# A change to a kernel

A Trainium2 kernel in Tile for eight cores. Each change is traced through the code before it is run; then its result is given, and at the end why.

## The inputs

From the reference program:

~~~python
kernel_name = 'mk_xattn_ffn_d1_seqx_r4_1a51a3'
~~~

The reference program's inputs, by name, type and shape, before any split over the cores:

~~~text
x: bfloat16 [4, 512, 512]
ctx_2048: bfloat16 [4, 512, 512]
L0_xattn_Wh: bfloat16 [4, 128, 128]
L0_xattn_wg_w: bfloat16 [512, 512]
L0_xattn_wo_w: bfloat16 [512, 512]
L0_xattn_gn_gamma: bfloat16 [512]
L0_xattn_gn_beta: bfloat16 [512]
L0_ffn_Wg: bfloat16 [16, 512]
L0_ffn_W1: bfloat16 [16, 352, 512]
L0_ffn_W3: bfloat16 [16, 352, 512]
L0_ffn_W2: bfloat16 [16, 512, 352]
L0_ffn_Ws1: bfloat16 [704, 512]
L0_ffn_Ws3: bfloat16 [704, 512]
L0_ffn_Ws2: bfloat16 [512, 704]
~~~

## The kernel

This version passes the check below.

~~~python
import numpy as np
import ml_dtypes
from contextlib import ExitStack
import concourse.bass as bass
from concourse import mybir
from concourse.masks import make_identity
BF = mybir.dt.bfloat16
F32 = mybir.dt.float32
I32 = mybir.dt.int32
ALU = mybir.AluOpType
ACT = mybir.ActivationFunctionType
AX = mybir.AxisListType
ORDERED = {mybir.EngineType.PE, mybir.EngineType.DVE, mybir.EngineType.Activation, mybir.EngineType.Pool}
GROUPS = [list(range(8))]
H, HD, S, D, NB = 4, 128, 512, 512, 4
CAP = 64
LOW = 54
LN_EPS = 1e-5
GN_EPS = 1e-3
CH = (0, 128, 224)
SCH = (0, 128, 256, 384, 512, 576)
def input_shard_spec():
    e = ("core_a", "core_b", "hbm")
    return {
        "x": (None, e, None),
    }
def decay_table():
    gam = 1.0 - 2.0 ** (-5.0 - np.arange(H, dtype=np.float64))
    idx = np.arange(S, dtype=np.float64)
    expo = idx[None, :] - idx[:, None]
    dm = np.where(expo[None] <= 0, gam[:, None, None] ** np.minimum(expo, 0)[None], 0.0)
    dm = dm / np.sqrt(dm.sum(-1))[:, None, :] / np.sqrt(HD)
    t = dm.reshape(H, 8, 32, 2, 4, 128).transpose(1, 5, 0, 4, 3, 2)
    t = np.ascontiguousarray(t).reshape(8, 128, H * 4 * 64)
    odd = np.broadcast_to((np.arange(8) % 2)[:, None, None], (8, 128, 2)) ^ np.array([0, 1])
    return np.concatenate([t, odd], axis=2).astype(ml_dtypes.bfloat16)
def kernel(tc, ins, outs):
    with ExitStack() as es:
        es.enter_context(tc.manual_schedule(engines=ORDERED))
        body(tc, ins, outs[0], es)
def body(tc, ins, out, es):
    nc = tc.nc
    V, A, G, T, SP = nc.vector, nc.scalar, nc.gpsimd, nc.tensor, nc.sync
    mtab = nc.inline_tensor(decay_table(), name="decay_table")
    cp = es.enter_context(tc.sbuf_pool(name="const", bufs=1))
    bg = es.enter_context(tc.sbuf_pool(name="big", bufs=2))
    wk = es.enter_context(tc.sbuf_pool(name="work", bufs=2))
    pp = es.enter_context(tc.psum_pool(name="psum", bufs=7))
    att = ExitStack()
    ap = att.enter_context(tc.sbuf_pool(name="attn", bufs=1))
    pw = es.enter_context(tc.psum_pool(name="psumw", bufs=1))
    def ps(shape, dt=F32):
        return pp.tile(shape, dt, name="ps", tag="ps")
    epst = cp.tile([128, 2], F32, name="epst")
    V.memset(epst[:, 0:1], LN_EPS)
    V.memset(epst[:, 1:2], GN_EPS)
    wz = cp.tile([128, 512], BF, name="wz")
    V.memset(wz[:], 0.0)
    def ps1(shape, dt=F32):
        return pw.tile(shape, dt, name="ps1", tag="ps1")
    def warm(n):
        p = ps1([128, 512])
        for _ in range(n):
            T.matmul(p[:], lhsT=wz[:, 0:128], rhs=wz[:], start=True, stop=True)
    x_sb = ap.tile([128, 2, D], BF, name="x_sb")
    SP.dma_start(out=x_sb[:], in_=ins["x"][:].rearrange("b (s a) d -> (b s) a d", a=2))
    whT = ap.tile([128, H * HD], BF, name="whT")
    A.dma_start_transpose(out=whT[:], in_=ins["L0_xattn_Wh"][:].rearrange("h d e -> (h d) e"))
    A.preload_act_table_set("natural_log_exp_and_others")
    gb = ap.tile([8, 128], BF, name="gb")
    A.dma_start(out=gb[0:4, :], in_=ins["L0_xattn_gn_gamma"][:].rearrange("(k p) -> k p", p=128))
    A.dma_start(out=gb[4:8, :], in_=ins["L0_xattn_gn_beta"][:].rearrange("(k p) -> k p", p=128))
    ctx = bg.tile([128, NB, 4, D], BF, name="ctx", tag="big")
    for b in range(NB):
        for c0, c1 in (((0, D),) if b < NB - 1 else ((0, D // 2), (D // 2, D))):
            SP.dma_start(out=ctx[:, b, :, c0:c1], in_=ins["ctx_2048"][b, :, c0:c1].rearrange("(j p) d -> p j d", p=128))
    pid = SP.partition_id()
    mtp = ap.tile([128, H * 4 * 64 + 2], BF, name="mtp")
    SP.dma_start(out=mtp[:], in_=mtab[bass.ds(pid, 1)].rearrange("a p f -> (a p) f"))
    mt = mtp[:, 0:H * 256].rearrange("p (h j s) -> p h j s", h=H, j=4)
    wg = ap.tile([128, 4, D], BF, name="wg")
    SP.dma_start(out=wg[:], in_=ins["L0_xattn_wg_w"][:].rearrange("(k p) n -> p k n", p=128))
    wo = ap.tile([128, 4, D], BF, name="wo")
    SP.dma_start(out=wo[:], in_=ins["L0_xattn_wo_w"][:].rearrange("(k p) n -> p k n", p=128))
    wgT = cp.tile([128, 4, 16], BF, name="wgT")
    SP.dma_start_transpose(out=wgT[:], in_=ins["L0_ffn_Wg"][:])
    ws1T = cp.tile([128, 4, 704], BF, name="ws1T")
    ws3T = cp.tile([128, 4, 704], BF, name="ws3T")
    ws2T = cp.tile([128, 6, D], BF, name="ws2T")
    SP.dma_start_transpose(out=ws1T[:], in_=ins["L0_ffn_Ws1"][:])
    SP.dma_start_transpose(out=ws3T[:], in_=ins["L0_ffn_Ws3"][:])
    SP.dma_start_transpose(out=ws2T[:, 0:5], in_=ins["L0_ffn_Ws2"][:, 0:640])
    SP.dma_start_transpose(out=ws2T[:, 5], in_=ins["L0_ffn_Ws2"][:, 576:704])
    w1T = cp.tile([128, 4, 704], BF, name="w1T")
    w3T = cp.tile([128, 4, 704], BF, name="w3T")
    w2T = cp.tile([128, 3, 2 * D], BF, name="w2T")
    for w, n in ((w1T, "L0_ffn_W1"), (w3T, "L0_ffn_W3")):
        SP.dma_start_transpose(out=w[:], in_=ins[n][bass.ds(pid * 2, 2)].rearrange("e i d -> (e i) d"))
    ys = [cp.tile([128, 1, 8, D], BF, name="ys0"), cp.tile([128, 2, 8, D // 2], BF, name="ys1")]
    ident = cp.tile([128, 128], BF, name="ident")
    make_identity(nc, ident[:])
    less = ap.tile([128, 128], BF, name="less")
    G.memset(less[:], -1.0 / D)
    tri = cp.tile([128, 128], BF, name="tri")
    G.memset(tri[:], 1.0)
    G.affine_select(out=tri[:], in_=tri[:], compare_op=ALU.is_gt, fill=0.0, base=0,
                    pattern=[[1, 128]], channel_multiplier=-1)
    G.affine_select(out=tri[:], in_=tri[:], compare_op=ALU.not_equal, fill=-128.0, base=0,
                    pattern=[[1, 128]], channel_multiplier=-1)
    avg = cp.tile([128, 128], BF, name="avg")
    G.memset(avg[:], 1.0 / D)
    slot = cp.tile([128, CAP, 16], BF, name="slot")
    G.iota(slot[:], pattern=[[1, CAP], [0, 16]], base=-128, channel_multiplier=0, allow_small_or_imprecise_dtypes=True)
    hT = {(a, e): cp.tile([128, 3, 512], BF, name=f"hT{a}{e}") for a in range(2) for e in range(2)}
    for h in hT.values():
        G.memset(h[:].rearrange("p c (r s) -> p c r s", s=CAP)[:, :, :, LOW:], 0.0)
    mhalf = cp.tile([128, 1], F32, name="mhalf")
    G.memset(mhalf[:], -0.5)
    euler = cp.tile([128, 16], F32, name="euler")
    G.memset(euler[:], float(np.e))
    gm8 = cp.tile([128, 2, 8], F32, name="gm8")
    V.memset(gm8[:], -3e38)
    def rstd_of(dst, var, eps):
        A.activation(dst, var, ACT.Ln, bias=epst[:, eps:eps + 1])
        A.activation(dst, dst, ACT.Exp, scale=-0.5)
    def moments(src):
        st = wk.tile([128, 6], F32, name="st")
        V.bn_stats(st[:], src)
        mv = wk.tile([128, 2], F32, name="mv")
        V.bn_aggr(mv[:], st[:])
        return mv
    def rstd(mv):
        rs = wk.tile([128, 1], F32, name="rs")
        rstd_of(rs[:], mv[:, 1:2], 0)
        return rs
    warm(6)
    xn = ap.tile([128, 2, D], BF, name="xn")
    mvs = [moments(x_sb[:, a]) for a in range(2)]
    rss = [rstd(mv) for mv in mvs]
    for a in range(2):
        V.tensor_scalar(xn[:, a], x_sb[:, a], mvs[a][:, 0:1], rss[a][:], ALU.subtract, ALU.mult)
    whd = lambda h: whT[:, h * 128:(h + 1) * 128]
    gm = ap.tile([128, H, 128], BF, name="gm")
    wbar = ap.tile([128, H, 128], BF, name="wbar")
    wc = ap.tile([128, H, 128], BF, name="wc")
    p = ps([128, H, 128])
    for h in range(H):
        T.matmul(p[:, h], lhsT=whd(h), rhs=whd(h), start=True, stop=True)
    A.copy(gm[:], p[:])
    p = ps([128, H, 128])
    p2 = ps([128, H, 128])
    for h in range(H):
        T.matmul(p[:, h], lhsT=whd(h), rhs=less[:], start=True, stop=True)
        T.matmul(p2[:, h], lhsT=whd(h), rhs=ident[:], start=True, stop=False)
        T.matmul(p2[:, h], lhsT=whd(h), rhs=less[:], start=False, stop=True)
    A.copy(wbar[:], p[:])
    A.copy(wc[:], p2[:])
    xnT = ap.tile([128, 4, 256], BF, name="xnT")
    pt = ps([128, 4, 2, 128], BF)
    def flip_x(a):
        for k in range(4):
            T.transpose(pt[:, k, a], xn[:, a, k * 128:(k + 1) * 128], ident[:])
    ctxT = bg.tile([128, NB, H, S], BF, name="ctxT", tag="big")
    def flip_ctx(b, hh):
        p = ps([128, 2, 4, 128], BF)
        for h in range(2):
            for j in range(4):
                c0 = (2 * hh + h) * 128
                T.transpose(p[:, h, j], ctx[:, b, j, c0:c0 + 128], ident[:])
        dst = ctxT[:, b, 2 * hh:2 * hh + 2].rearrange("p h t -> p (h t)")
        src = p[:].rearrange("p h j t -> p (h j t)")
        if hh == 0 or b == NB - 1:
            V.tensor_copy(dst, src)
        else:
            A.copy(dst, src)
    qT = ap.tile([128, H, 256], BF, name="qT")
    wT = ap.tile([128, 2, 4, 128], BF, name="wT")
    wG = ap.tile([128, 2, 4, 128], BF, name="wG")
    wB = ap.tile([128, 2, 4, 128], BF, name="wB")
    gbT = ap.tile([128, 8], BF, name="gbT")
    def gn(i, ks):
        n = ks.stop - ks.start
        return gbT[:, 4 * i + ks.start:4 * i + ks.stop].unsqueeze(2).broadcast_to([128, n, 128])
    def queries(hh):
        p = ps([128, 2, 256])
        for h in range(2):
            T.matmul(p[:, h], lhsT=gm[:, 2 * hh + h], rhs=xnT[:, 2 * hh + h], start=True, stop=True)
        A.copy(qT[:, 2 * hh:2 * hh + 2], p[:])
    pg = {}
    def gate(a, i):
        pg[a, i] = ps([128, 2, 128])
        for g in range(2):
            for k in range(4):
                c0 = (2 * i + g) * 128
                T.matmul(pg[a, i][:, g], lhsT=wg[:, k, c0:c0 + 128], rhs=xnT[:, k, a * 128:(a + 1) * 128],
                         start=k == 0, stop=k == 3)
    def gate_fold(a, i):
        ks = slice(2 * i, 2 * i + 2)
        for j, t in enumerate((wG, wB)):
            V.scalar_tensor_tensor(t[:, a, ks], pg[a, i][:], 0.0, gn(j, ks), ALU.max, ALU.mult)
    def gate_relu(a, i):
        A.activation(wT[:, a, 2 * i:2 * i + 2], pg[a, i][:], ACT.Relu)
    def fold_gate(a, i):
        ks = slice(2 * i, 2 * i + 2)
        G.tensor_tensor(wG[:, a, ks], wT[:, a, ks], gn(0, ks), ALU.mult)
        G.tensor_tensor(wB[:, a, ks], wT[:, a, ks], gn(1, ks), ALU.mult)
    at = ap.tile([128, H, 4, 64], BF, name="at")
    uT = ap.tile([128, H, 256], BF, name="uT")
    def scores(h):
        p = ps([128, 4, 64])
        for b in range(NB):
            for j in range(4):
                T.matmul(p[:, j], lhsT=ctxT[:, b, h, j * 128:(j + 1) * 128],
                         rhs=qT[:, h].rearrange("p (a t) -> p a t", a=2)[:, :, b * 32:(b + 1) * 32],
                         start=b == 0 and j == 0, stop=b == 3 and j == 3, skip_group_check=True)
        tm = wk.tile([128, 4, 64], BF, name="tm")
        A.activation(tm[:], p[:], ACT.Abs)
        tb = wk.tile([128, 4, 64], BF, name="tb")
        V.tensor_tensor(tb[:], tm[:], mt[:, h], ALU.mult)
        V.tensor_scalar(at[:, h], tb[:], 1.0, None, ALU.max)
    def mix(h):
        p = ps([128, 2, 128])
        for b in range(NB):
            for j in range(4):
                T.matmul(p[:, :, b * 32:(b + 1) * 32], lhsT=ctx[:, b, j, h * 128:(h + 1) * 128], rhs=at[:, h, j],
                         start=j == 0, stop=j == 3)
        A.copy(uT[:, h], p[:].rearrange("p a t -> p (a t)"))
    def project(h, a):
        for g in range(H):
            T.matmul(po[a][:, g], lhsT=wc[:, h] if g == h else wbar[:, h], rhs=uT[:, h, a * 128:(a + 1) * 128],
                     start=h == 0 and g == 0, stop=h == 3 and g == 3, skip_group_check=True)
    px = [ps([128, D]), None]
    def start_residual(a):
        T.matmul(px[a][:], lhsT=ident[:], rhs=x_sb[:, a], start=True, stop=False)
    flip_x(0)
    flip_x(1)
    V.tensor_copy(xnT[:], pt[:].rearrange("p k a t -> p k (a t)"))
    for b in range(NB):
        for hh in range(2):
            flip_ctx(b, hh)
        if b == 0:
            queries(0)
            queries(1)
    for h in range(H):
        scores(h)
    pgb = ps([128, 8], BF)
    T.transpose(pgb[:], gb[:], ident[0:8, 0:8])
    V.tensor_copy(gbT[:], pgb[:])
    po = [None, None]
    gate(0, 0)
    gate(0, 1)
    mix(0)
    gate_fold(0, 0)
    mix(1)
    gate_fold(0, 1)
    mix(2)
    po[0] = ps([128, H, 128])
    project(0, 0)
    mix(3)
    project(1, 0)
    project(2, 0)
    project(3, 0)
    t1 = ap.tile([128, 2, 4, 128], BF, name="t1")
    zT = ap.tile([128, 2, 4, 128], BF, name="zT")
    rv = ap.tile([128, 2, 128], F32, name="rv")
    rb = ap.tile([128, 2, 128], BF, name="rb")
    half = lambda t, a: t[:, :, a * 128:(a + 1) * 128]
    sq = [wk.tile([128, H, 128], BF, name="sq") for _ in range(2)]
    def squares(a, i):
        A.activation(sq[a][:, 2 * i:2 * i + 2], po[a][:, 2 * i:2 * i + 2], ACT.Square)
    def gated(a, i):
        ks = slice(2 * i, 2 * i + 2)
        V.tensor_tensor(t1[:, a, ks], po[a][:, ks], wG[:, a, ks], ALU.mult)
    def variance(a):
        pv = ps([128, 128])
        for g in range(H):
            T.matmul(pv[:], lhsT=avg[:], rhs=sq[a][:, g], start=g == 0, stop=g == 3)
        A.activation(rv[:, a], pv[:], ACT.Ln, bias=epst[:, 1:2])
        A.activation(rb[:, a], rv[:, a], ACT.Exp, scale=-0.5)
    def scaled(a, i):
        ks = slice(2 * i, 2 * i + 2)
        V.tensor_tensor(zT[:, a, ks], t1[:, a, ks], rb[:, a].unsqueeze(1).broadcast_to([128, 2, 128]), ALU.mult)
    def add_shift(a, i):
        ks = slice(2 * i, 2 * i + 2)
        V.tensor_tensor(zT[:, a, ks], zT[:, a, ks], wB[:, a, ks], ALU.add)
    def shift(a):
        for k in range(4):
            T.matmul(px[a][:], lhsT=wB[:, a, k], rhs=wo[:, k], start=False, stop=False)
    def residual(a, i):
        for k in (2 * i, 2 * i + 1):
            T.matmul(px[a][:], lhsT=zT[:, a, k], rhs=wo[:, k], start=False, stop=k == 3)
    for i in range(2):
        squares(0, i)
    gate(1, 0)
    for i in range(2):
        gated(0, i)
    gate_relu(1, 0)
    fold_gate(1, 0)
    start_residual(0)
    variance(0)
    gate(1, 1)
    gate_relu(1, 1)
    fold_gate(1, 1)
    po[1] = ps([128, H, 128])
    for h in range(H):
        project(h, 1)
    px[1] = ps([128, D])
    for i in range(2):
            squares(1, i)
    for i in range(2):
        scaled(0, i)
    for i in range(2):
        add_shift(0, i)
        residual(0, i)
    gated(1, 0)
    variance(1)
    start_residual(1)
    shift(1)
    oddf = cp.tile([128, 2], F32, name="oddf")
    G.tensor_copy(oddf[:], mtp[:, H * 256:H * 256 + 2])
    wgP = cp.tile([128, 4, 8, 2], BF, name="wgP")
    wgt = cp.tile([128, 4, 8, 2], BF, name="wgt")
    wg4 = wgT[:].rearrange("p k (s e) -> p k s e", e=2)
    G.tensor_scalar(wgt[:], wg4, oddf[:, 1:2], None, ALU.mult)
    for e in range(2):
        G.tensor_scalar(wgP[:, :, :, e], wg4[:, :, :, 1 - e], oddf[:, 0:1], None, ALU.mult)
    G.tensor_tensor(wgP[:], wgP[:], wgt[:], ALU.add)
    G.memset(ws2T[0:64, 5], 0.0)
    ws13 = cp.tile([128, 4, 128], BF, name="ws13")
    for w, wt in enumerate((ws1T, ws3T)):
        G.tensor_copy(ws13[:, :, 64 * w:64 * w + 64], wt[:, :, 640:704])
    xn2 = cp.tile([128, 2, D], BF, name="xn2")
    x1 = cp.tile([128, 2, D], F32, name="x1")
    xn2T = cp.tile([128, 4, 256], BF, name="xn2T")
    cw = cp.tile([128, 2, 16], BF, name="cw")
    f = cp.tile([128, 2, 16], BF, name="f")
    rk = cp.tile([128, 2, 16], BF, name="rk")
    rt = lambda n, w: wk.tile([128, w], F32, name=n)
    ex, mk, mx = ([rt(n + str(a), w) for a in range(2)] for n, w in (("ex", 16), ("mk", 16), ("mx", 1)))
    def flip_tokens(a, copy, ks=range(4), later=False):
        p = ps([128, len(ks), 128], BF)
        for i, k in enumerate(ks):
            T.transpose(p[:, i], xn2[:, a, k * 128:(k + 1) * 128], ident[:])
        done = lambda: copy(half(xn2T, a)[:, ks[0]:ks[-1] + 1], p[:])
        return done if later else done()
    def logits(a):
        pl = ps1([128, 16]) if a == 0 else ps([128, 16])
        logits_part(pl, a, range(4))
        return pl
    def logits_part(pl, a, ks):
        for k in ks:
            T.matmul(pl[:], lhsT=xn2T[:, k, a * 128:(a + 1) * 128], rhs=wgP[:, k].rearrange("p s e -> p (s e)"),
                     start=k == 0, stop=k == 3)
    def route_groups(a, between=()):
        lg = pl[a][:].rearrange("p (g e) -> p g e", g=4)
        between = iter(between)
        V.tensor_reduce(gm8[:, a, 0:4], lg, AX.X, ALU.max)
        next(between, lambda: None)()
        g8 = rt("g8", 8)
        V.max(g8[:], gm8[:, a])
        next(between, lambda: None)()
        out_ = rt("out_", 4)
        V.tensor_scalar(out_[:], gm8[:, a, 0:4], g8[:, 1:2], -1e30, ALU.is_lt, ALU.mult)
        next(between, lambda: None)()
        V.tensor_tensor(mk[a][:].rearrange("p (g e) -> p g e", g=4), lg,
                        out_[:].unsqueeze(2).broadcast_to([128, 4, 4]), ALU.add)
        next(between, lambda: None)()
    def route_experts(a):
        m8 = rt("m8", 8)
        V.max(m8[:], mk[a][:])
        V.tensor_scalar(f[:, a], mk[a][:], m8[:, 3:4], None, ALU.is_ge)
    def top_logit(a):
        V.tensor_reduce(mx[a][:], pl[a][:], AX.X, ALU.max)
    def below_top(a):
        V.tensor_scalar(ex[a][:], pl[a][:], mx[a][:], None, ALU.subtract)
    def exponentials(a):
        G.tensor_tensor(ex[a][:], euler[:], ex[a][:], ALU.pow)
    def weights(a):
        sm = rt("sm", 1)
        V.tensor_reduce(sm[:], ex[a][:], AX.X, ALU.add)
        rc = rt("rc", 1)
        V.reciprocal(rc[:], sm[:])
        V.scalar_tensor_tensor(cw[:, a], ex[a][:], rc[:], f[:, a], ALU.mult, ALU.mult)
    hs = cp.tile([128, 6, 256], BF, name="hs")
    G.memset(hs[0:64, 5, 128:256], 0.0)
    def shared_up(a, i, cs=(0, 1), inside=lambda: None):
        p = ps([128, 2, 2, 128])
        for w, wt in enumerate((ws1T, ws3T)):
            for c in cs:
                c0 = SCH[2 * i + c]
                if (w, c) == (1, 1):
                    inside()
                alone = i == 2 and cs == (1,)
                if alone and w == 1:
                    continue
                for k in range(4):
                    T.matmul(p[:, w, c], lhsT=ws13[:, k] if alone else wt[:, k, c0:c0 + 128],
                             rhs=half(xn2T, a)[:, k], start=k == 0, stop=k == 3)
        return a, i, p, cs
    def first_products():
        pl = ps1([128, 16])
        p = ps([128, 2, 2, 128])
        def part(w, c, ks):
            for k in ks:
                T.matmul(p[:, w, c], lhsT=(ws1T, ws3T)[w][:, k, SCH[c]:SCH[c] + 128], rhs=half(xn2T, 0)[:, k],
                         start=(w, c, k) == (0, 0, 0), stop=(w, c, k) == (1, 1, 3), skip_group_check=True)
        logits_part(pl, 0, (0, 1))
        part(0, 0, (0, 1))
        part(0, 1, (0, 1))
        logits_part(pl, 0, (2, 3))
        part(0, 0, (2, 3))
        part(0, 1, (2, 3))
        part(1, 0, range(4))
        part(1, 1, range(4))
        return pl, (0, 0, p, (0, 1))
    def shared_act(a, i, p, cs):
        sl = wk.tile([128, 2, 128], BF, name="sl")
        if i == 2 and cs == (1,):
            A.activation(sl[64:128, 1], p[0:64, 0, 1], ACT.Silu)
            V.tensor_tensor(half(hs, a)[64:128, 5], sl[64:128, 1], p[64:128, 0, 1], ALU.mult)
        else:
            c = slice(cs[0], cs[-1] + 1)
            A.activation(sl[:, c], p[:, 0, c], ACT.Silu)
            V.tensor_tensor(half(hs, a)[:, 2 * i + cs[0]:2 * i + cs[-1] + 1], sl[:, c], p[:, 1, c], ALU.mult)
    def shared_part(a, c, cols=slice(0, D)):
        return half(hs, a)[:, c], ws2T[:, c, cols]
    def shared_down(a):
        p = ps([128, D])
        for c in range(6):
            l, r = shared_part(a, c)
            T.matmul(p[:], lhsT=l, rhs=r, start=c == 0, stop=c == 5)
        V.tensor_tensor(x1[:, a], p[:], x1[:, a], ALU.add)
    over = cp.tile([128, 6], I32, name="over")
    flag = cp.tile([128, 5], BF, name="flag")
    high = cp.tile([128, 2, 2], F32, name="high")
    any_ = cp.tile([128, 1], F32, name="any")
    def count_over():
        p = ps([128, 2, 16])
        T.matmul(p[:], lhsT=avg[:], rhs=f[:], start=True, stop=True)
        top = wk.tile([128, 1], F32, name="top")
        V.tensor_reduce(top[:], p[:], AX.XY, ALU.max)
        V.tensor_scalar(flag[:, 4:5], top[:], (CAP + 0.5) / D, None, ALU.is_gt)
    def count_high():
        for a in range(2):
            first = xr[a][:].rearrange("p r k (e c) -> p e (r k) c", e=2)[:, :, :, LOW]
            V.tensor_reduce(high[:, a], first, AX.X, ALU.max, apply_absolute_value=True)
        V.tensor_scalar(flag[:, 0:4], high[:].rearrange("p a e -> p (a e)"), 0.0, None, ALU.is_gt)
    def load_flags():
        p = ps([128, 5])
        T.matmul(p[:], lhsT=avg[:], rhs=flag[:], start=True, stop=True)
        V.tensor_scalar(over[:, 0:5], p[:], 0.0, None, ALU.is_gt)
        V.tensor_reduce(any_[:], p[:], AX.X, ALU.max)
        V.tensor_scalar(over[:, 5:6], any_[:], 0.0, None, ALU.is_gt)
    def up_high(a, e):
        n = 8 * (CAP - LOW)
        p = ps1([128, 2, 3, n])
        for w, wt in enumerate((w1T, w3T)):
            for c in range(3):
                c0 = e * 352 + CH[c]
                for k in range(4):
                    T.matmul(p[:, w, c].rearrange("p (j q c) -> p j q c", q=2, c=CAP - LOW), lhsT=wt[:, k, c0:c0 + 128],
                             rhs=picked(a, e, k, LOW, CAP), start=k == 0, stop=k == 3)
        sl = fb.tile([128, 3, n], BF, name="slh")
        A.activation(sl[:], p[:, 0], ACT.Silu)
        V.tensor_tensor(hT[a, e][:].rearrange("p c (r s) -> p c r s", s=CAP)[:, :, :, LOW:],
                        sl[:].rearrange("p c (r s) -> p c r s", r=8),
                        p[:, 1].rearrange("p c (r s) -> p c r s", r=8), ALU.mult)
    def serve_rest():
        load = lambda i: nc.values_load(over[0:1, i:i + 1], min_val=0, max_val=1)
        n = load(5)
        with tc.If(n > 0, preferred_fallthrough_block=False):
            for i, (a, e) in enumerate(hT):
                m = load(i)
                with tc.If(m > 0):
                    up_high(a, e)
            serve_over(load(4))
    def serve_over(n):
        with tc.If(n > 0):
            wres = cp.tile([128, 2, 8, 2], F32, name="wres")
            V.scalar_tensor_tensor(wres[:].rearrange("p a s e -> p a (s e)"), rk[:], float(CAP - 128), cw[:],
                                   ALU.is_ge, ALU.mult)
            wex = cp.tile([128, 2, 8, 2], F32, name="wex")
            V.tensor_scalar(wex[:], wres[:], oddf[:, 1:2], None, ALU.mult)
            for e in range(2):
                V.scalar_tensor_tensor(wex[:, :, :, e], wres[:, :, :, 1 - e], oddf[:, 0:1], wex[:, :, :, e],
                                       ALU.mult, ALU.add)
            wcol = wex[:].rearrange("p a s e -> p a (s e)")
            with tc.For_i(0, 16, 1) as i:
                wT13 = []
                for n_, nm in (("L0_ffn_W1", "n1"), ("L0_ffn_W3", "n3")):
                    nat = fb.tile([128, 3, D], BF, name="nat", tag="nat")
                    for c in range(3):
                        SP.dma_start(out=nat[:, c], in_=ins[n_][bass.ds(i, 1), CH[c]:CH[c] + 128]
                                     .rearrange("e i d -> (e i) d"))
                    wt = fb.tile([128, 4, 384], BF, name="wt" + nm)
                    for c in range(3):
                        p = ps1([128, 4, 128], BF)
                        for k in range(4):
                            T.transpose(p[:, k], nat[:, c, k * 128:(k + 1) * 128], ident[:])
                        V.tensor_copy(wt[:, :, c * 128:(c + 1) * 128], p[:])
                    wT13.append(wt)
                nat2 = fb.tile([128, 4, 352], BF, name="nat2")
                SP.dma_start(out=nat2[:], in_=ins["L0_ffn_W2"][bass.ds(i, 1)]
                             .rearrange("e (k p) i -> p (e k) i", p=128))
                wt2 = fb.tile([128, 3, D], BF, name="wt2")
                for c in range(3):
                    p = ps1([128, 4, 128], BF)
                    for k in range(4):
                        T.transpose(p[:, k], nat2[:, k, CH[c]:CH[c] + 128], ident[:])
                    V.tensor_copy(wt2[:, c], p[:].rearrange("p k d -> p (k d)"))
                G.memset(wt2[0:32, 2], 0.0)
                ho = fb.tile([128, 3, 256], BF, name="ho")
                for c in range(3):
                    p = ps1([128, 2, 256])
                    for w in range(2):
                        for k in range(4):
                            T.matmul(p[:, w], lhsT=wT13[w][:, k, c * 128:(c + 1) * 128], rhs=xn2T[:, k],
                                     start=k == 0, stop=k == 3)
                    so = fb.tile([128, 256], BF, name="so")
                    A.activation(so[:], p[:, 0], ACT.Silu)
                    V.tensor_tensor(ho[:, c], so[:], p[:, 1], ALU.mult)
                for a in range(2):
                    p = ps1([128, D])
                    for c in range(3):
                        T.matmul(p[:], lhsT=ho[:, c, a * 128:(a + 1) * 128], rhs=wt2[:, c],
                                 start=c == 0, stop=c == 2)
                    V.scalar_tensor_tensor(x1[:, a], p[:], wcol[:, a, bass.ds(i, 1)], x1[:, a],
                                           ALU.mult, ALU.add)
    sel = [cp.tile([128, CAP, 16], BF, name=f"sel{i}") for i in range(2)]
    xs = [cp.tile([128, 8, 4, 128], BF, name=f"xs{i}") for i in range(2)]
    xr = [cp.tile([128, 8, 4, 128], BF, name=f"xr{i}") for i in range(2)]
    def rank(a):
        pr = ps([128, 16])
        T.matmul(pr[:], lhsT=tri[:], rhs=f[:, a], start=True, stop=True)
        V.tensor_copy(rk[:, a], pr[:])
    def select(a):
        V.tensor_tensor(sel[a][:], slot[:], rk[:, a].unsqueeze(1).broadcast_to([128, CAP, 16]), ALU.is_equal)
    def by_slot(t):
        return t[:].rearrange("p c (s e) -> p s e c", e=2)
    def pack(a, k, copies):
        for g, copy in enumerate(copies):
            if copy is None:
                continue
            p = ps([128, 4, 128])
            T.matmul(p[:].rearrange("p s (e c) -> p s e c", e=2), lhsT=xn2[:, a, k * 128:(k + 1) * 128],
                     rhs=by_slot(sel[a])[:, 4 * g:4 * g + 4], start=True, stop=True)
            copy(xs[a][:, 4 * g:4 * g + 4, k], p[:])
    def dispatch(a):
        with tc.collective(replica_groups=GROUPS, shared_outs=[xr[a][:]], sems=1, stream=f"xr{a}") as cc:
            (recv,) = cc.sems
            inc = cc.remote_dma_broadcast_einops(
                xr[a][:].rearrange("p r k c -> p r (k c)"), xs[a][:].rearrange("p s k c -> p s (k c)"),
                remote_sem=recv, rearrange="R p S f -> S p R f")
            cc.wait_inc(recv, inc, acquire=[xr[a][:]])
    ret = [cp.tile([128, 8, 128], BF, name=f"ret{i}") for i in range(2)]
    def weigh(a):
        sw2 = cp.tile([128, 8, 2, CAP], BF, name=f"sw{a}")
        G.tensor_tensor(sw2[:], by_slot(sel[a]), cw[:, a].rearrange("p (s e) -> p s e", e=2).unsqueeze(3)
                        .broadcast_to([128, 8, 2, CAP]), ALU.mult)
        return sw2
    def weigh_flip(a, sw2):
        SP.dma_start_transpose(out=ret[a][:], in_=sw2[:].rearrange("p r e c -> p (r e c)"))
    def picked(a, e, k, s0=0, s1=LOW):
        base = xr[a][:, 0, k]
        lead = tuple(base.ap[0])
        if e == 0:
            return bass.AP(base.tensor, base.offset + s0, [lead, (1024, 4), (512 + CAP, 2), (1, s1 - s0)])
        return bass.AP(base.tensor, base.offset + 512 + s0, [lead, (1024, 4), (CAP - 512, 2), (1, s1 - s0)])
    def up(a, e, after={}):
        by_sender = lambda t: t.rearrange("p (r c) -> p r c", r=8)
        for c in range(3):
            pa = []
            for w in (w1T, w3T):
                p = ps([128, 8 * LOW])
                for k in range(4):
                    c0 = e * 352 + CH[c]
                    T.matmul(p[:].rearrange("p (j q c) -> p j q c", q=2, c=LOW), lhsT=w[:, k, c0:c0 + 128],
                             rhs=picked(a, e, k), start=k == 0, stop=k == 3)
                pa.append(p)
            sl = wk.tile([128, 8 * LOW], BF, name="sle")
            A.activation(sl[:], pa[0][:], ACT.Silu)
            V.tensor_tensor(hT[a, e][:, c].rearrange("p (r s) -> p r s", r=8)[:, :, 0:LOW], by_sender(sl[:]),
                            by_sender(pa[1][:]), ALU.mult)
            after.get(c, lambda: None)()
    def down(a, e, cb=0):
        n = ys[a].shape[3]
        for j in range(4):
            last = (a, e, cb, j) == (1, 1, 1, 3)
            m = n // 2 if last else n
            for q in range(n // m):
                p = ps([128, m])
                c0 = cb * n + q * m
                for c in range(3):
                    T.matmul(p[:], lhsT=hT[a, e][:, c, j * 128:(j + 1) * 128], rhs=w2T[:, c, e * D + c0:e * D + c0 + m],
                             start=c == 0, stop=c == 2)
                tail = (a, e, cb) == (1, 1, 1) and j > 1
                lo, hi = (V.tensor_copy, V.tensor_copy) if last and q == 0 else (A.copy, A.copy if tail else V.tensor_copy)
                lo(ys[a][0:64, cb, 2 * j + e, q * m:(q + 1) * m], p[0:64])
                hi(ys[a][64:128, cb, 2 * j + 1 - e, q * m:(q + 1) * m], p[64:128])
    rcv = bg.tile([128, 2, 8 * D], BF, name="rcv", tag="big")
    fa = bg.tile([128, 2, 8 * D], BF, name="fa", tag="big")
    fin = [cp.tile([128, D], BF, name=f"fin{i}") for i in range(2)]
    def block(t, a, cb):
        n = ys[a].shape[3]
        return t[:, a, cb * 8 * n:(cb + 1) * 8 * n].rearrange("p (r f) -> p r f", r=8)
    def to_owner(a, cb=0):
        dst = block(rcv, a, cb)
        recv = sems.pop()
        inc = cc.remote_dma_broadcast_einops(dst, ys[a][:, cb], remote_sem=recv, rearrange="R p S f -> S p R f")
        cc.wait_inc(recv, inc, acquire=[dst])
    def finish(a, cb=0):
        n = ys[a].shape[3]
        src, dst, cols = block(rcv, a, cb), block(fa, a, cb), slice(cb * n, (cb + 1) * n)
        m = n // 2 if (a, cb) == (1, 1) else n
        subs = []
        for c0 in range(cb * n, (cb + 1) * n, m):
            sub = slice(c0, c0 + m)
            first = [shared_part(a, c, sub) for c in range(6)] if a == 1 else []
            second = [(ret[a][:, r], src[:, r, c0 - cb * n:c0 - cb * n + m]) for r in range(8)]
            if (a, cb) == (1, 0):
                second.append(first.pop())
            subs.append((sub, ps([128, m]), first, second))
        for sub, p, first, second in subs:
            for i, (l, r) in enumerate(first):
                T.matmul(p[:], lhsT=l, rhs=r, start=i == 0, stop=False)
        for sub, p, first, second in subs:
            for i, (l, r) in enumerate(second):
                T.matmul(p[:], lhsT=l, rhs=r, start=not first and i == 0, stop=i == len(second) - 1)
            V.tensor_tensor(fin[a][:, sub], p[:], x1[:, a, sub], ALU.add)
        recv = sems.pop()
        inc = cc.remote_dma_broadcast_einops(dst, fin[a][:, cols], remote_sem=recv, repeat="R p f -> S p R f")
        cc.wait_inc(recv, inc, acquire=[dst])
    def store(a, cb=0):
        n = ys[a].shape[3]
        src = block(fa, a, cb)
        return [(SP if b % 2 == 0 else A).dma_start(
            out=out[b].rearrange("(r s a) d -> a s r d", a=2, s=32)[a][:, :, cb * n:(cb + 1) * n],
            in_=src[b * 32:(b + 1) * 32]) for b in range(NB)]
    def negated(mv, rs):
        nb = rt("nb", 1)
        V.scalar_tensor_tensor(nb[:], mv[:, 0:1], -1.0, rs[:], ALU.mult, ALU.mult)
        return nb
    def normalise(a, nb, rs):
        A.activation(xn2[:, a], px[a][:], ACT.Identity, bias=nb[:], scale=rs[:])
    mv = moments(px[0][:])
    gated(1, 1)
    rs = rstd(mv)
    for i in range(2):
        scaled(1, i)
        residual(1, i)
    for c in range(2):
        cols = slice(256 * c, 256 * c + 256)
        V.tensor_scalar(xn2[:, 0, cols], px[0][:, cols], mv[:, 0:1], rs[:], ALU.subtract, ALU.mult)
        flip_tokens(0, A.copy, range(2 * c, 2 * c + 2))
    A.preload_act_table_set("silu_and_others")
    mv = moments(px[1][:])
    rs = wk.tile([128, 1], F32, name="rs")
    G.tensor_scalar(rs[:], mv[:, 1:2], LN_EPS, None, ALU.add)
    G.tensor_tensor(rs[:], rs[:], mhalf[:], ALU.pow)
    nb = rt("nb", 1)
    G.tensor_scalar(nb[:], mv[:, 0:1], rs[:], -1.0, ALU.mult, ALU.mult)
    pl, u = first_products()
    pl, u = [pl, None], [u]
    att.close()
    fb = es.enter_context(tc.sbuf_pool(name="spill", bufs=1))
    route_groups(0)
    route_experts(0)
    shared_act(*u[0])
    normalise(1, nb, rs)
    u.append(shared_up(0, 1, inside=lambda: rank(0)))
    A.copy(x1[:, 0], px[0][:])
    select(0)
    u.append(shared_up(0, 2))
    flipped = flip_tokens(1, V.tensor_copy, later=True)
    shared_act(*u[1])
    flipped()
    pack(0, 0, (A.copy, V.tensor_copy))
    pl[1] = logits(1)
    shared_act(*u[2])
    pack(0, 1, (A.copy, V.tensor_copy))
    route_groups(1, [lambda: top_logit(0), lambda: below_top(0), lambda: top_logit(1), lambda: below_top(1)])
    exponentials(0)
    route_experts(1)
    pack(0, 2, (A.copy, V.tensor_copy))
    pack(0, 3, (A.copy, A.copy))
    A.copy(x1[:, 1], px[1][:])
    dispatch(0)
    u.append(shared_up(1, 0))
    u.append(shared_up(1, 2, (0,)))
    rank(1)
    select(1)
    u.append(shared_up(1, 1))
    shared_act(*u[3])
    exponentials(1)
    shared_act(*u[4])
    pack(1, 0, (A.copy, V.tensor_copy))
    pack(1, 1, (A.copy, V.tensor_copy))
    pack(1, 2, (A.copy, V.tensor_copy))
    pack(1, 3, (A.copy, A.copy))
    dispatch(1)
    w2f = ins["L0_ffn_W2"][bass.ds(pid * 2, 2)].rearrange("e d i -> (e d) i")
    SP.dma_start_transpose(out=w2T[:, 0:2], in_=w2f[:, 0:256])
    SP.dma_start_transpose(out=w2T[:, 2], in_=w2f[:, 224:352])
    shared_act(*u[5])
    for a in range(2):
        weights(a)
    sw = [weigh(a) for a in range(2)]
    G.memset(w2T[0:32, 2], 0.0)
    count_over()
    shared_down(0)
    up(0, 0)
    count_high()
    for a in range(2):
        weigh_flip(a, sw[a])
    up(0, 1, {0: load_flags, 1: serve_rest})
    pieces = ((0, 0), (1, 0), (1, 1))
    ex = ExitStack()
    cc = ex.enter_context(tc.collective(replica_groups=GROUPS, sems=6, stream="ret",
                                        shared_outs=[block(t, a, cb) for t in (rcv, fa) for a, cb in pieces]))
    sems = list(cc.sems)
    down(0, 0)
    down(0, 1)
    to_owner(0)
    up(1, 0)
    finish(0)
    up(1, 1)
    store(0)
    down(1, 0, 0)
    down(1, 1, 0)
    to_owner(1, 0)
    down(1, 0, 1)
    down(1, 1, 1)
    to_owner(1, 1)
    u = shared_up(1, 2, (1,))
    shared_act(*u)
    finish(1, 0)
    finish(1, 1)
    store(1, 0)
    store(1, 1)
    ex.close()
~~~

## The check

Each version is built for the chip and then run in the instruction-level simulator with its race detector on. The run must end, and the outputs must be finite and agree with the reference within bounds. A version can fail by a data race, a semaphore race, a deadlock, NaN or inf, wrong values, a read of memory that it has not written, or a refusal by the build. The simulator fills memory that was never written with NaN and refuses most reads of bytes that still belong to an earlier tile. Tile gives a tile its slot at its first write; tiles of one tag take their slots in the order in which the code first writes them, while other ready work may be reordered; a deadlock over slots is found when the kernel is built.

## Change 1, to the kernel above

~~~diff
--- before.py
+++ after.py
@@ -14,7 +14,7 @@
 GROUPS = [list(range(8))]
 H, HD, S, D, NB = 4, 128, 512, 512, 4
 CAP = 64
-LOW = 54
+LOW = 50
 LN_EPS = 1e-5
 GN_EPS = 1e-3
 CH = (0, 128, 224)
@@ -110,7 +110,7 @@
     avg = cp.tile([128, 128], BF, name="avg")
     G.memset(avg[:], 1.0 / D)
     slot = cp.tile([128, CAP, 16], BF, name="slot")
-    G.iota(slot[:], pattern=[[1, CAP], [0, 16]], base=-128, channel_multiplier=0, allow_small_or_imprecise_dtypes=True)
+    G.iota(slot[:], pattern=[[1, CAP], [0, 16]], base=-140, channel_multiplier=0, allow_small_or_imprecise_dtypes=True)
     hT = {(a, e): cp.tile([128, 3, 512], BF, name=f"hT{a}{e}") for a in range(2) for e in range(2)}
     for h in hT.values():
         G.memset(h[:].rearrange("p c (r s) -> p c r s", s=CAP)[:, :, :, LOW:], 0.0)
@@ -439,7 +439,7 @@
         T.matmul(p[:], lhsT=avg[:], rhs=f[:], start=True, stop=True)
         top = wk.tile([128, 1], F32, name="top")
         V.tensor_reduce(top[:], p[:], AX.XY, ALU.max)
-        V.tensor_scalar(flag[:, 4:5], top[:], (CAP + 0.5) / D, None, ALU.is_gt)
+        V.tensor_scalar(flag[:, 4:5], top[:], (52 + 0.5) / D, None, ALU.is_gt)
     def count_high():
         for a in range(2):
             first = xr[a][:].rearrange("p r k (e c) -> p e (r k) c", e=2)[:, :, :, LOW]
@@ -477,7 +477,7 @@
     def serve_over(n):
         with tc.If(n > 0):
             wres = cp.tile([128, 2, 8, 2], F32, name="wres")
-            V.scalar_tensor_tensor(wres[:].rearrange("p a s e -> p a (s e)"), rk[:], float(CAP - 128), cw[:],
+            V.scalar_tensor_tensor(wres[:].rearrange("p a s e -> p a (s e)"), rk[:], float(52 - 128), cw[:],
                                    ALU.is_ge, ALU.mult)
             wex = cp.tile([128, 2, 8, 2], F32, name="wex")
             V.tensor_scalar(wex[:], wres[:], oddf[:, 1:2], None, ALU.mult)
~~~

### Trace

1. The hunks, in order.
 - `LOW = 54` becomes 50. It reaches the `hT` memset, `count_high`, `up_high` (PSUM tag `ps1`, SBUF tile `slh`), `picked` and `up` (tag `ps`).
 - The `slot` iota base goes from -128 to -140. It is read by `select`.
 - The threshold of `flag[:, 4:5]` goes from `CAP + 0.5` to `52 + 0.5`.
 - The `wres` threshold goes from `CAP - 128` to `52 - 128`.
 - No semaphore, DMA or tag name is altered.

2. Base -140. `tri` is 1 where column > row and -128 on the diagonal, so `rk` for a chosen token is rank - 128, and for an unchosen one it is a count of 0 or more. `slot` now holds -140 + c for c = 0..63, that is -140..-77.
 - Rank 0 (-128) meets c = 12, rank 38 (-90) meets c = 50, and rank 51 (-77) meets c = 63. Slots 0..11 stay empty.
 - All values are integers of magnitude below 256, exact in bf16. An unchosen token, with `rk` >= 0, meets no slot.
 - Capacity is therefore 52 per sender and expert.

3. Do the overflow thresholds fit 52? `count_over` takes count/512 and compares it with 52.5/512: 52 gives no flag, 53 gives one. `wres` keeps `rk >= -76`, which is rank 52 and above. Unchosen rows pass the comparison but carry `cw` = 0 through `f`. Slots take ranks 0..51 and the spill takes 52 onward, with no gap and no double count.

4. Does `count_high` still detect a filled high part, with slots shifted by 12? It reads slot `LOW` = 50, which holds rank 38. Slots fill contiguously from 12, so an empty slot 50 means 51..63 are empty too. The test remains sound. It will be true more often (39 or more chosen tokens), which makes the high path busier.

5. `hT` coverage: the memset writes slots 50..63, `up` writes 0..49, and `up_high` rewrites 50..63. All 64 per sender are covered before `down`. Empty slots 0..11 receive zero columns from `pack`, because `sel` is zero there, so they are written.

6. `up` with LOW = 50: `p = ps([128, 8 * LOW])` is 400 fp32 = 1600 bytes, inside one bank. `picked(a, e, k)` yields 4 x 2 x 50 = 400 columns, matching the output view. `picked` with s0 = 50 and s1 = 64 gives 14 per sender, 112 in all, and its last element for e = 0 is at 3*1024 + 576 + 63 within a k block, inside the row.

7. `up_high`: `n = 8 * (CAP - LOW)` was 8 x 10 = 80 and is now 8 x 14 = 112. `p = ps1([128, 2, 3, n])` is fp32, since `ps1` defaults to `dt=F32`. Bytes per partition:
 - before: 2 x 3 x 80 x 4 = 1920, inside 2048;
 - now: 2 x 3 x 112 x 4 = 2688, above 2048.

 The `LOW` edit has therefore pushed this tile past one bank.

8. Is there PSUM for it? `pp` has `bufs=7` on tag `ps`. Its largest tiles, such as `[128, H, 128]` fp32, are 2048 bytes, so it takes 7 banks. `pw` has `bufs=1` on tag `ps1`, sized to the largest tile of that tag. PSUM is padded to banks, so 2688 bytes takes 2 banks. Total: 7 + 2 = 9 banks, 18432 bytes against 16384. The Trainium skill's PSUM page gives 8 banks of 2 KiB per partition. The space does not exist.

9. Could the matmul alone be legal if space were found? Output blocks `p[:, w, c]` lie 448 bytes apart. (0,0) starts at 0, (0,2) at 896, (1,0) at 1344, (1,1) at 1792 and (1,2) at 2240. Block (1,1) spans 1792..2240 and crosses byte 2048. The PSUM page says that one matmul output must stay within one bank, so this instruction is illegal as well.

10. Does the code get built when the flags are false? `serve_rest` is called through `up(0, 1, {... 1: serve_rest})`. `tc.If` is runtime control, and the Python loop over `hT` traces `up_high` for all four (a, e) pairs. The oversized tile is therefore present in every build, whatever the data.

11. Remaining growth: `slh` is 3 x 112 x 2 = 672 bytes against 480, and `sle` shrinks. This is small. No queue order or wait changes.

12. Weighing: the routing arithmetic (shift 12, capacity 52) is consistent and would give right values. The first thing met is the `ps1` tile of 2688 bytes, beyond one bank and beyond the eight banks in total, met at build time on every schedule. The forecast is a refusal by the build.

Verdict before the run: the build refuses it (chance of passing: 3 in 100).

### Result

The version was refused by the build.

~~~text
ValueError: Not enough space for pool "psumw" with 4 kb per partition, max_allocated=0 in MemoryType.PSUM. There was 1 banks left
Pool allocated at kernel.py:61
~~~

## Trying a fix

Steps 7 and 8 found it: the 2688-byte `ps1` tile in `up_high` pads to two banks, the message's 4 kb for `psumw`, while tag `ps` holds seven of eight, leaving the 1 bank reported. One `c` at a time, both products fit, and `LOW = 50` stays.

~~~diff
--- before.py
+++ after.py
@@ -454,16 +454,16 @@
     def up_high(a, e):
         n = 8 * (CAP - LOW)
-        p = ps1([128, 2, 3, n])
-        for w, wt in enumerate((w1T, w3T)):
-            for c in range(3):
-                c0 = e * 352 + CH[c]
+        sl = fb.tile([128, 3, n], BF, name="slh")
+        for c in range(3):
+            p = ps1([128, 2, n])
+            c0 = e * 352 + CH[c]
+            for w, wt in enumerate((w1T, w3T)):
                 for k in range(4):
-                    T.matmul(p[:, w, c].rearrange("p (j q c) -> p j q c", q=2, c=CAP - LOW), lhsT=wt[:, k, c0:c0 + 128],
+                    T.matmul(p[:, w].rearrange("p (j q c) -> p j q c", q=2, c=CAP - LOW), lhsT=wt[:, k, c0:c0 + 128],
                              rhs=picked(a, e, k, LOW, CAP), start=k == 0, stop=k == 3)
-        sl = fb.tile([128, 3, n], BF, name="slh")
-        A.activation(sl[:], p[:, 0], ACT.Silu)
-        V.tensor_tensor(hT[a, e][:].rearrange("p c (r s) -> p c r s", s=CAP)[:, :, :, LOW:],
-                        sl[:].rearrange("p c (r s) -> p c r s", r=8),
-                        p[:, 1].rearrange("p c (r s) -> p c r s", r=8), ALU.mult)
+            A.activation(sl[:, c], p[:, 0], ACT.Silu)
+            V.tensor_tensor(hT[a, e][:, c].rearrange("p (r s) -> p r s", s=CAP)[:, :, LOW:],
+                            sl[:, c].rearrange("p (r s) -> p r s", r=8),
+                            p[:, 1].rearrange("p (r s) -> p r s", r=8), ALU.mult)
     def serve_rest():
         load = lambda i: nc.values_load(over[0:1, i:i + 1], min_val=0, max_val=1)
~~~

Each `up_high` tile is 2 x 112 x 4 = 896 bytes, so the largest `ps1` tile is again 2048 bytes and the pools take 7 + 1 = 8 banks. The single slot is now reused three times per call; each reuse waits for the last reader of the tile before it (within a call, the preceding multiply), which depends only on earlier work, so no cycle forms. Slots 50 to 63 keep their values. The remaining risk is the high or spill path, which runs on more data than before. Chance of passing: 88 in 100.

The patched version passed the check.

The run confirms that the patched version builds and passes, with `LOW = 50`, base -140 and both thresholds of 52 kept; it was not run on a chip. The patch cures the fault. Inside `up_high`, the products of the next `c` now wait for the multiply before them, since `ps1` has one slot. The run does not show which runtime arms were taken.

## Why change 1 failed

The rule comes from the Trainium skill's PSUM page: a partition has 8 banks of 2 KiB. A tag's slots are sized to its largest tile and padded to whole banks, and the pools must fit together. With `LOW = 54` the tile in `up_high` took 1920 bytes, below the 2048 of the largest `ps1` tiles, so it did not set the size of the tag.

On a chip. The build refuses this version, so no program exists and nothing reaches a chip.

The trace in hindsight. Steps 7 and 8 decided it, and both hold. Step 10 supports them, since the arm is traced in every build.

Step 9 named a second fault: block (1,1) at 1792..2240 crosses byte 2048. The message does not report it. The patched version lacks it, as each 896-byte tile stays inside one bank.

The arithmetic of steps 2 to 4 about base -140 and capacity 52 was not run in the failing version. The patched version keeps that base and both thresholds of 52, and it passed the check.

To carry over. When a constant sets a PSUM tile's width, recompute the bytes of every tile it reaches, those under runtime `If` arms included. Round the largest tile of each tag up to whole banks, multiply by `bufs`, and compare the sum over the pools open at the same time with 8.
